# A change to a kernel

A Trainium2 kernel in raw Bass. Each change is traced through the code before it is run; then its result is given, and at the end why.

## The inputs

From the reference program:

~~~python
kernel_name = 'mk_cond_seq_d2_seqx_r8_97dd11'
~~~

The reference program's inputs, by name, type and shape:

~~~text
x: float32 [16, 128, 144]
cond_1152: float32 [16, 144]
L0_cond_W_qkv: float32 [144, 432]
L0_cond_b_qkv: float32 [432]
L0_cond_W_proj: float32 [144, 144]
L0_cond_b_proj: float32 [144]
L0_cond_W_fc1: float32 [144, 576]
L0_cond_b_fc1: float32 [576]
L0_cond_W_fc2: float32 [576, 144]
L0_cond_b_fc2: float32 [144]
L0_cond_W_ada: float32 [144, 864]
L0_cond_b_ada: float32 [864]
L1_cond_P: float32 [144, 64]
L1_cond_W: float32 [2016, 144]
L1_cond_b: float32 [2016]
~~~

## The kernel

This version passes the check below. Parts that the changes do not touch are left out, as marked.

~~~python
from contextlib import ExitStack
from math import factorial
import concourse.bass as bass
from concourse import mybir
ALU = mybir.AluOpType
ACT = mybir.ActivationFunctionType
AX = mybir.AxisListType
F32 = mybir.dt.float32
BF16 = mybir.dt.bfloat16
I32 = mybir.dt.int32
class Links:
    def __init__(self, eng, sem, apart=None):
        self.eng, self.sem, self.base, self.n, self.apart = eng, sem, 0, 0, apart
    def link(self, ins):
        self.n += 1
        ins.then_inc(self.sem, 1)
        wait(self.eng, self.sem, self.base + self.n, self.apart)
    def mark(self, ins):
        self.n += 1
        ins.then_inc(self.sem, 1)
        return self.n
# ... lines 22 to 36 left out
def wait(eng, sem, value, apart=None):
    if isinstance(value, int) and value <= 0:
        return
    eng.wait_ge(sem, value)
    if apart is not None and not isinstance(value, int):
        eng.sem_inc(apart, 1)
def adaln_block_then_rotation(nc, x, cond, W_qkv, b_qkv, W_proj, b_proj, W_fc1, b_fc1, W_fc2, b_fc2,
                              W_ada, b_ada, P, W, bvec, gates_dram, out):
    B, L, C = x.shape
    H = 16
    D = C // H
    FF = W_fc1.shape[1]
    RD = P.shape[1]
    NSK = W.shape[0]
# ... lines 51 to 54 left out
    SL = 64
    NP6 = 6 * D
    NC = B // 2
    FK = FF // 128
    FR = FF - 128 * FK
# ... lines 60 to 70 stand in the diff
        def sem(name):
            return ctx.enter_context(nc.semaphore(name))
        bank = [ctx.enter_context(nc.psum_tensor(f"bank{i}", [128, 512], F32)) for i in range(8)]
# ... lines 74 to 79 left out
        wproj = sb("wproj", [128, 4, C])
# ... lines 81 to 83 left out
        ident = sb("ident", [128, 128])
        identb = sb("identb", [128, 128], BF16)
        eye2 = sb("eye2", [128, RD])
        ones = sb("ones", [128, 32])
        halves = sb("halves", [128, 128])
        lower = sb("lower", [128, RD])
# ... lines 90 to 95 stand in the diff
        sumrow = sb("sumrow", [128, 4, 128])
        sil = sb("sil", [B, C])
        sexp = sb("sexp", [B, C])
        sT1, sT2 = sb("sT1", [C1, B]), sb("sT2", [K2, B])
# ... lines 100 to 106 left out
        hT1, hT2 = sb("hT1", [C1, 128]), sb("hT2", [128, 128])
        qk32 = sb("qk32", [128, 2, C])
        res = sb("res", [128, 2, C])
        qs = sb("qs", [128, H, SL], BF16)
        ks = sb("ks", [128, H, SL], BF16)
# ... lines 112 to 114 left out
        V = [sb(f"V{p}", [128, H, 32]) for p in range(2)]
        nmax = sb("nmax", [128, 2, 8])
        nmr = sb("nmr", [128, 2, 8])
        NM = sb("NM", [128, 2, SL], BF16)
# ... lines 119 to 124 left out
        gT = [sb(f"gT{p}", [128, FK + 1, 128]) for p in range(2)]
# ... lines 126 to 137 left out
        zm = sb("zm", [128, 1])
        cG = sb("cG", [128, RD])
        cB, c, w = sb("cB", [128, 1]), sb("c", [128, 1]), sb("w", [128, 1])
# ... lines 141 to 149 stand in the diff
        fro = sb("fro", [128, NC])
        over = sb("over", [128, NC, XSQ])
        nsc = sb("nsc", [128, NC])
        mstep = sb("mstep", [128, NC])
        flag = sb("flag", [1, 2], I32)
        s_ldc, s_lda, s_ldw, s_ldx, s_ldq, s_ldp, s_ldm, s_ldP = (
            sem(n) for n in ("s_ldc", "s_lda", "s_ldw", "s_ldx", "s_ldq", "s_ldp", "s_ldm", "s_ldP"))
# ... lines 157 to 170 stand in the diff
         s_nmT, s_NMT, s_ST, s_E, s_pv, s_on, s_proj, s_x1, s_st1) = (
            sem(n) for n in ("s_xn", "s_xnT", "s_hT", "s_qkv", "s_qk32", "s_v144", "s_V", "s_hi", "s_rest", "s_mid", "s_lo",
                             "s_QKp", "s_QKT", "s_S", "s_max", "s_nm", "s_nmT", "s_NMT", "s_ST", "s_E", "s_pv",
                             "s_on", "s_proj", "s_x1", "s_st1"))
        s_zm, s_sel, s_Grow, s_Gstep, s_root, s_Brow, s_Bstep, s_O, s_sums, s_rsum, s_div, s_pr = (
            sem(n) for n in ("s_zm", "s_sel", "s_Grow", "s_Gstep", "s_root", "s_Brow", "s_Bstep", "s_O", "s_sums", "s_rsum", "s_div", "s_pr"))
        s_diag, s_dred, s_usc, s_ETp, s_ET, s_UTp, s_UT, s_Up, s_U, s_Mp, s_M = (
            sem(n) for n in ("s_diag", "s_dred", "s_usc", "s_ETp", "s_ET", "s_UTp", "s_UT", "s_Up", "s_U", "s_Mp", "s_M"))
# ... lines 179 to 186 left out
        def within(b, first, last):
            return not isinstance(b, int) or first <= b <= last
        def normalizing(b):
            return within(b, -2, B - 3)
        def prepares(b):
            return within(b, -1, B - 2)
        def scoring(b):
            return within(b, 0, B - 1)
        def weighing(b):
# ... lines 196 to 203 stand in the diff
        PLACES = (((0, 3, 1), (3, 2, 2), (4, 1, 1)), ((2, 3, 1), (0, 2, 5), (1, 1, 1)))
        def heads_of(t, which):
# ... lines 206 to 239 left out
        def _(pool):
            lk = Links(pool, o_pool, s_apart[0])
            link = lk.link
            made = {}
            def make(ins, done):
                made[done] = made.get(done, 0) + 1
                ins.then_inc(done, 1)
                pool.wait_ge(done, made[done])
            def diagonal(t, own=slice(0, 128)):
                size = t.shape[1]
                make(nc.gpsimd.affine_select(out=t, in_=zeros[own, 0:size], compare_op=ALU.not_equal, fill=1.0,
                                             base=0, pattern=[[-1, size]], channel_multiplier=1), k_id)
            def below_diagonal(t, own, fill):
                make(nc.gpsimd.affine_select(out=t, in_=zeros[own, 0:RD], compare_op=ALU.is_ge, fill=fill,
                                             base=0, pattern=[[1, RD]], channel_multiplier=-1), k_id)
            lo, hi = slice(0, 64), slice(64, 128)
            make(nc.gpsimd.memset(zeros[:, :], 0.0), k_zero)
# ... lines 257 to 311 stand in the diff
                link(nc.gpsimd.tensor_scalar(rstd[:, :], var, EPS, None, ALU.add))
                nc.gpsimd.tensor_tensor(rstd[:, :], rstd[:, :], mhalf[:, :], ALU.pow).then_inc(done, 1)
            inverse_roots(s_var1, 1, s_rstd1)
            def rest(b, which, stack):
                wait(pool, s_hi, 2 * b + 1 + which, s_apart[0])
                wait(pool, s_lo, 2 * b, s_apart[0])
                nc.gpsimd.tensor_tensor(heads_of(res, which), heads_of(qk32, which),
                                        parts_of(stack, PLACES[which][0][0], 1, 1), ALU.subtract).then_inc(s_rest, 1)
# ... lines 320 to 323 left out
            def selector(k, n):
                wait(pool, s_Brow, k - 3, s_apart[0])
                nc.gpsimd.tensor_copy(sel[:, n, :], ident[:, bass.ds(k, 1)].to_broadcast([128, 128])).then_inc(s_sel, 1)
            def square_root(k):
                wait(pool, s_Gstep, k + 1, s_apart[0])
                at = bass.ds(k, 1)
                link(nc.gpsimd.tensor_tensor(root[:, at], rec[:, at], mhalf[:, 0:1], ALU.pow))
                nc.gpsimd.tensor_tensor(nroot2[:, at], root[:, at], mtwo[:, :], ALU.mult).then_inc(s_root, 1)
            def masked_column(k):
# ... lines 333 to 338 stand in the diff
                nc.gpsimd.tensor_copy(V[parity][:, :, 0:D], v144[:, :].rearrange("p (h d) -> p h d", h=H)).then_inc(s_V, 1)
            def added(b):
                wait(pool, s_pr, b + 2, s_apart[0])
                xb = x_all[:, bass.ds(b, 1), :].rearrange("p a c -> p (a c)")
                nc.gpsimd.tensor_tensor(xb, xb, tmp[:, :], ALU.add).then_inc(s_x1, 1)
            def attention(b, parity):
                for q in range(4):
                    if q == 3 and closing(b):
                        added(b - 2)
# ... lines 348 to 353 stand in the diff
                    if q == 1 and prepares(b):
                        low(b + 1, 0, qs)
                        low(b + 1, 1, ks)
                    if scoring(b) and not (isinstance(b, int) and b == B - 1 and q > 0):
# ... lines 358 to 372 left out
        def _(act):
            lk = Links(act, o_act)
            link = lk.link
# ... lines 376 to 382 left out
            act.wait_ge(k_pad, 1)
# ... lines 384 to 387 left out
            for n in range(4):
                wait(act, s_wTp, n + 1)
                nc.scalar.activation(wskT1[:, 504 * n:504 * n + 504], bank[2 * (n % 2)][:, 0:504], ACT.Copy).then_inc(s_wTd1, 1)
# ... lines 391 to 399 stand in the diff
                for t, m, n in ((hT1[:, :], mod1, C1), (hT2[0:C2, :], mod2, C2)):
                    nc.scalar.activation(t, src[0:n, (0 if n == C1 else 128):(128 if n == C1 else 256)], ACT.Identity,
                                         bias=m[:, row, bass.ds(b, 1)], scale=m[:, row + 1, bass.ds(b, 1)]).then_inc(done, 1)
            def attention(b, parity):
                if weighing(b):
                    act.wait_ge(s_nmT, b)
                    wait(act, s_ST, 4 * b - 4)
                    nc.scalar.activation(NMT[:, :], bank[0][:, 256:320].bitcast(BF16), ACT.Copy).then_inc(s_NMT, 1)
# ... lines 408 to 421 left out
                if closing(b):
                    act.wait_ge(s_pv, 4 * b - 4)
                    nc.scalar.activation(Osb[:, :], bank[5][:, :], ACT.Copy).then_inc(s_O, 1)
                if weighing(b):
                    exponentials(b - 1, 0)
                if prepares(b):
                    for which, stack in enumerate((qs, ks)):
                        place = PLACES[which][1]
                        wait(act, s_rest, 2 * b + 3 + which)
                        nc.scalar.activation(parts_of(stack, *place), heads_of(res, which).to_broadcast([128, H, place[1], D]),
# ... lines 432 to 441 stand in the diff
                    modulated(b + 2, s_xnT, s_hT, s_qkv, b + 2, 0, bank[0])
                if weighing(b):
                    exponentials(b - 1, 3)
            def exponentials(b, q):
                act.wait_ge(s_ST, 4 * b + q + 1)
                wait(act, s_sums, b)
                nc.scalar.activation(E[:, q, :, :].rearrange("p i t -> p (i t)"), bank[4][:, :],
                                     ACT.Exp).then_inc(s_E, 1)
            def stacks_transposed(b, parity, n):
                wait(act, s_QKp, 2 * b + n + 1)
                wait(act, s_ST, 4 * b - 6 + 2 * n)
                nc.scalar.activation(QT[parity][n][:, :, :].rearrange("p g t -> p (g t)"),
                                     bank[2][:, 0:256].bitcast(BF16), ACT.Copy).then_inc(s_QKT, 1)
                for p in range(2):
                    own = slice(64 * p, 64 * p + 64)
                    nc.scalar.activation(KT[parity][n][own, p, :, :].rearrange("p g t -> p (g t)"),
# ... lines 458 to 463 stand in the diff
                wait(act, m_fc2, b - 1)
                nc.scalar.activation(gT[parity][:, 0:FK, :].rearrange("p k t -> p (k t)"), bank[1][:, :],
                                     ACT.Gelu_apprx_tanh).then_inc(m_gT, 1)
                nc.scalar.activation(gT[parity][0:FR, FK, :], bank[2][0:FR, 0:128], ACT.Gelu_apprx_tanh).then_inc(m_gT, 1)
            def mlp(b, parity):
                if within(b, 0, B - 1):
# ... lines 470 to 472 left out
            lk.paired(mlp, 0, *MLP)
        @block.vector
        def _(dve):
            lk = Links(dve, o_dve)
            link = lk.link
# ... lines 478 to 483 stand in the diff
            nc.vector.tensor_copy(Z[:, 2 * RD:3 * RD], bank[7][:, RD:2 * RD]).then_inc(s_Z, 1)
            nc.vector.tensor_copy(Z[:, RD:2 * RD], eye2[:, :]).then_inc(s_Z, 1)
            nc.vector.tensor_copy(PT[:, :], bank[7][0:RD, 2 * RD:2 * RD + C]).then_inc(s_Z, 1)
            dve.wait_ge(s_sil, 1)
            link(TS(sexp[:, :], sexp[:, :], 1.0, None, ALU.add))
            link(nc.vector.reciprocal(sexp[:, :], sexp[:, :]))
            TT(sil[:, :], cond_sb[:, :], sexp[:, :], ALU.mult).then_inc(s_sil, 1)
            dve.wait_ge(s_sTp, 1)
            dve.wait_ge(k_id, N_ID)
# ... lines 493 to 499 left out
            for m, n, o in ((mod1, C1, 0), (mod2, C2, 64)):
# ... lines 501 to 503 left out
                TS(mm[:, :, 1, :], ps[:, :, 1, :], 1.0, None, ALU.add).then_inc(s_mod, 1)
            nc.vector.tensor_copy(gates_sb[:, :], bank[6][0:B, 128:128 + 2 * C]).then_inc(s_gsb, 1)
            dve.wait_ge(s_ldx, 64)
            for b in range(B):
                ins = nc.vector.bn_stats(stats[:, b, :], x_all[:, b, :])
            link(ins)
# ... lines 510 to 602 stand in the diff
                   mv[:, bass.ds(b, 1), 0:1].rearrange("p a c -> p (a c)"), rstd[:, bass.ds(b, 1)],
                   ALU.subtract, ALU.mult).then_inc(done, 1)
            def eliminations(k, G, B):
                if B:
                    j, jp = bass.ds(k - 1, 1), bass.ds(k - 1 + 2 * RD, 1)
# ... lines 608 to 649 left out
            def attention(b, parity):
                for q in range(4):
# ... lines 652 to 665 left out
                        divided(b - 2)
                    if q == 2 and normalizing(b):
# ... lines 668 to 673 stand in the diff
                parts = NM[:, :, 0:24].rearrange("p s (g r) -> p s g r", r=3)
                link(nc.vector.tensor_copy(parts[:, :, :, 0], nmax[:, :, :]))
                link(TT(nmr[:, :, :], nmax[:, :, :], parts[:, :, :, 0], ALU.subtract))
                link(nc.vector.tensor_copy(parts[:, :, :, 1], nmr[:, :, :]))
                TT(parts[:, :, :, 2], nmr[:, :, :], parts[:, :, :, 1], ALU.subtract).then_inc(s_nm, 1)
# ... lines 679 to 686 stand in the diff
            ins.then_inc(s_var2, 1)
            dve.wait_ge(s_diag, 2)
            nc.vector.tensor_reduce(usc[:, 0:1], dG[:, :], AX.X, ALU.add).then_inc(s_dred, 1)
            nc.vector.tensor_reduce(usc[:, 1:2], dB[:, :], AX.X, ALU.add).then_inc(s_dred, 1)
# ... lines 691 to 700 left out
            for p in range(2):
                dve.wait_ge(s_Mp, p + 1)
                for n in range(3):
                    cnt = 3 if n < 2 else 2
                    dst = M_all[:, :, :].rearrange("d (c b) n -> d c b n", b=2)[:, 3 * n:3 * n + cnt, p, :]
                    nc.vector.tensor_copy(dst, bank[2 + 3 * p + n][0:RD, 0:cnt * C].rearrange(
                        "d (c n) -> d c n", c=cnt)).then_inc(s_M, 1)
            def mlp(b, parity):
# ... lines 709 to 728 left out
                if within(b, -2, B - 3):
                    normalized(b + 2, m_xnT, m_xn)
            lk.paired(mlp, 1, *MLP)
        @block.tensor
        def _(pe):
# ... lines 734 to 739 stand in the diff
            mm(bank[7][:, 0:RD], twice(p2[:, :, :]), p2[:, 0, :], start=False, stop=True)
            mm(bank[7][:, RD:2 * RD], twice(p1[0:RD, :, :]), ident[0:RD, 0:RD], start=True, stop=True)
            mm(bank[7][0:RD, 2 * RD:2 * RD + C1], p1[:, 0, :], ident[:, :], start=True, stop=True)
            mm(bank[7][0:RD, 2 * RD + C1:2 * RD + C], p2[:, 0, :], ident[0:C2, 0:C2], start=True, stop=True).then_inc(s_Gp, 1)
            pe.wait_ge(s_sil, 2)
            pe.transpose(bank[6][0:C1, 0:B], sil[:, 0:C1], ident[0:B, 0:B])
            pe.transpose(bank[6][0:C2, B:2 * B], sil[:, C1:C], ident[0:B, 0:B]).then_inc(s_sTp, 1)
# ... lines 747 to 757 left out
            for kind, col in enumerate((0, 1, 3, 4)):
                for o, c0, n in ((0, 0, C1), (64, C1, C2)):
                    cols = slice(col * C + c0, col * C + c0 + n)
                    dst = bank[6][0:n, o + B * kind:o + B * kind + B]
                    mm(dst, wada1[:, cols], sT1[:, :], start=True, stop=False)
                    mm(dst, wada2[:, cols], sT2[:, :], start=False, stop=True)
            for n, col in enumerate((2, 5)):
                dst = bank[6][0:B, 128 + C * n:128 + C * n + C]
                mm(dst, sT1[:, :], wada1[:, col * C:col * C + C], start=True, stop=False)
                ins = mm(dst, sT2[:, :], wada2[:, col * C:col * C + C], start=False, stop=True)
            ins.then_inc(s_adaP, 1)
            pe.wait_ge(s_wTd1, 4)
            pe.wait_ge(s_wTd2, 4)
# ... lines 771 to 835 stand in the diff
                pe.transpose(bank[0][:, 0:128], xn[:, 0:C1], ident[:, :])
                pe.transpose(bank[0][0:C2, 128:256], xn[:, C1:C], ident[:, :]).then_inc(done, 1)
            def qkv(b):
# ... lines 839 to 842 left out
                mm(bank[1][:, 0:3 * C], hT2[:, :], wqkv2[:, :], start=False, stop=True).then_inc(s_qkv, 1)
            def stacks_T(b, n):
                wait(pe, s_lo, 2 * b + 2)
                wait(pe, s_QKT, 6 * b + 3 * n)
                for which, stack in enumerate((qs, ks)):
                    for g in range(4):
                        h = 2 * (4 * n + g)
                        at = 256 * which + 64 * g
# ... lines 851 to 860 left out
            def scores_T(q, b, parity):
                wait(pe, s_NMT, b + 1)
                wait(pe, s_E, 4 * b + q)
                for i in range(4):
                    dst = bank[4][:, 128 * i:128 * i + 128]
# ... lines 866 to 868 left out
            def values(q, b, parity):
# ... lines 870 to 873 left out
                for i in range(4):
                    own, cols = slice(32 * i, 32 * i + 32), slice(128 * q, 128 * q + 128)
                    ins = mm(bank[5][own, cols], V[parity][:, head(q, i), :], E[:, q, i, :], start=True, stop=True)
                ins.then_inc(s_pv, 1)
            def sums(b):
                wait(pe, s_pr, b + 1)
                for q in range(4):
                    for i in range(4):
                        own = slice(32 * i, 32 * i + 32)
# ... lines 883 to 903 left out
            def attention(b, parity):
                for q in range(4):
# ... lines 906 to 908 left out
                    if q == 0:
                        if weighing(b):
                            pe.wait_ge(s_nm, b)
                            wait(pe, s_NMT, b - 1)
                            wait(pe, s_hT, min(2 * b + 4, 2 * B) if isinstance(b, int) else 2 * b + 4)
                            pe.transpose(bank[0][:, 256:320].bitcast(BF16), NM[:, :, :].rearrange("p s n -> p (s n)"),
                                         identb[:, :]).then_inc(s_nmT, 1)
                        if prepares(b):
# ... lines 917 to 922 stand in the diff
                        B_row(k - 1, (q + 3) % 4)
                    if q == 0 and closing(b):
# ... lines 925 to 933 stand in the diff
                    if q == 1 and closing(b):
                        division(b - 2)
                    if weighing(b):
# ... lines 937 to 948 stand in the diff
            pe.wait_ge(s_ET, 2)
            pe.wait_ge(s_V, B)
            mm(bank[1][:, 0:C], twice(ET[:, :, :]), PT[:, :], start=True, stop=True).then_inc(s_UTp, 1)
# ... lines 952 to 960 stand in the diff
                    ins = mm(bank[2 + 3 * p + c // 3][0:RD, C * (c % 3):C * (c % 3) + C], Xm[own, c, :], UT[own, :],
                             start=True, stop=True)
                ins.then_inc(s_Mp, 1)
            def fc1(b):
                wait(pe, m_hT, 2 * b + 2)
                wait(pe, m_gT, 2 * b)
                for k in range(FK + 1):
                    n = 128 if k < FK else FR
                    dst = bank[1][:, 128 * k:128 * k + 128] if k < FK else bank[2][0:FR, 0:128]
# ... lines 970 to 1015 left out
def kernel(**inputs):
# ... lines 1017 to 1026 left out
    B, L, C = inputs["x"].shape
# ... lines 1028 to 1032 left out
~~~

## The check

Each version is built for the chip and then run in the instruction-level simulator with its race detector on. The run must end, and the outputs must be finite and agree with the reference within bounds. A version can fail by a data race, a semaphore race, a deadlock, NaN or inf, wrong values, a read of memory that it has not written, or a refusal by the build. The simulator fills memory that was never written with NaN and refuses most reads of bytes that still belong to an earlier tile. The race detector takes semaphore waits and drains, with what follows from them, as order. Queue order serves between TensorE's matmuls and transposes, except in the row-tile case below; on another engine it does not order a compute instruction's write after an earlier compute instruction's read, whatever the distance. It also counts as data races, when nothing orders them, two engines on one PSUM bank and 32-partition quadrant, reads included; two matmuls from different row tiles of one tiling mode into one bank and quadrant; and two Pool instructions in which different Q7 cores both read or both write the same 16 partitions, the cores being counted from each operand's start partition. A wait on an engine's compute instruction covers its earlier compute instructions. Most reads of SBUF or PSUM bytes last written under another tensor's name are refused, padding included.

## Change 1, to the kernel above

~~~diff
--- before.py
+++ after.py
@@ -60,11 +60,12 @@
     WP = 126
     WK = NSK // WP
     QB = RD // B
-    N_ID, N_ALL = 16, 31
+    N_ID, N_ALL, N_FILL = 8, 12, 20
     SQ = 4
+    DEG = 12
     THETA = 1.58
     XSQ = 12
-    assert L == 128 and NSK == RD * (RD - 1) // 2 and WP * WK == NSK and B % 2 == 0
+    assert B >= DEG + SQ and L == 128 and NSK == RD * (RD - 1) // 2 and WP * WK == NSK and B % 2 == 0
     with ExitStack() as ctx:
         def sb(name, shape, dt=F32):
             return ctx.enter_context(nc.sbuf_tensor(name, shape, dt))
@@ -90,6 +91,10 @@
         negmask = sb("negmask", [128, RD])
         headsel = sb("headsel", [128, 2, 8, 128], BF16)
         zeros = sb("zeros", [128, 128])
+        hs = sb("hs", [128, 2, 8])
+        eye8 = sb("eye8", [128, 8, RD])
+        coef = sb("coef", [128, DEG - 1])
+        ckI = sb("ckI", [128, 128])
         mhalf = sb("mhalf", [128, B])
         mtwo = sb("mtwo", [128, 1])
         sumsel = sb("sumsel", [128, 4, 32])
@@ -141,9 +146,7 @@
         dG, dB, usc = sb("dG", [128, RD]), sb("dB", [128, RD]), sb("usc", [128, 4])
         v = sb("v", [B, NSK + 1])
         A0, Bm = sb("A0", [128, NC, RD]), sb("Bm", [128, NC, RD])
-        Cm, Dm, Fm = sb("Cm", [128, NC, RD]), sb("Dm", [128, NC, RD]), sb("Fm", [128, NC, RD])
-        eo = [sb(f"eo{i}", [128, NC, 2, RD]) for i in range(3)]
-        T1 = sb("T1", [128, NC, 2, RD])
+        Dm = sb("Dm", [128, NC, RD])
         Xm = sb("Xm", [128, NC, RD])
         Ym = sb("Ym", [128, NC, RD])
         rowsq = sb("rowsq", [128, NC])
@@ -157,14 +160,13 @@
         s_gst, s_gld, s_out = sem("s_gst"), sem("s_gld"), sem("s_out")
         o_dve, o_act, o_pool = sem("o_dve"), sem("o_act"), sem("o_pool")
         s_apart = [sem(f"s_apart{i}") for i in range(4)]
-        k_id, k_zero, k_all, k_pad = sem("k_id"), sem("k_zero"), sem("k_all"), sem("k_pad")
+        k_id, k_zero, k_all, k_pad, k_fill, k_more = (sem(n) for n in ("k_id", "k_zero", "k_all", "k_pad", "k_fill", "k_more"))
         s_sil, s_sTp, s_sT, s_adaP, s_mod, s_gsb, s_wTp, s_wTd1, s_wTd2, s_vP, s_v = (
             sem(n) for n in ("s_sil", "s_sTp", "s_sT", "s_adaP", "s_mod", "s_gsb", "s_wTp", "s_wTd1", "s_wTd2", "s_vP", "s_v"))
         s_LP, s_L, s_LTp, s_B, s_rsq, s_frp, s_anyp, s_flag = (
             sem(n) for n in ("s_LP", "s_L", "s_LTp", "s_B", "s_rsq", "s_frp", "s_anyp", "s_flag"))
-        s_Bs, s_nCp, s_C, s_DFp0, s_DFp, s_DF, s_hp, s_h, s_XY, s_over, s_sqp, s_sqX, s_sqY, s_xsp, s_xs, s_xd, s_R = (
-            sem(n) for n in ("s_Bs", "s_nCp", "s_C", "s_DFp0", "s_DFp", "s_DF", "s_hp", "s_h", "s_XY", "s_over", "s_sqp",
-                             "s_sqX", "s_sqY", "s_xsp", "s_xs", "s_xd", "s_R"))
+        s_Bs, s_ck, s_typ, s_Y, s_X, s_Xp, s_xsp, s_xs, s_xd, s_R = (
+            sem(n) for n in ("s_Bs", "s_ck", "s_typ", "s_Y", "s_X", "s_Xp", "s_xsp", "s_xs", "s_xd", "s_R"))
         s_Gp, s_Z, s_var1, s_rstd1, s_var2, s_rstd2 = (
             sem(n) for n in ("s_Gp", "s_Z", "s_var1", "s_rstd1", "s_var2", "s_rstd2"))
         (s_xn, s_xnT, s_hT, s_qkv, s_qk32, s_v144, s_V, s_hi, s_rest, s_mid, s_lo, s_QKp, s_QKT, s_S, s_max, s_nm,
@@ -196,8 +198,14 @@
             return within(b, 1, B)
         def closing(b):
             return within(b, 2, B + 1)
-        ATTENTION = (-2, 2, B - 3, B + 1)
+        ATTENTION = (-2, 2, DEG - 1, B + 1)
         MLP = (-2, 4, B - 3, B + 2)
+        def only(b, step):
+            return isinstance(b, int) and b == step
+        def term(b):
+            return within(b, 2, DEG)
+        def squaring(b):
+            return isinstance(b, int) and DEG + 2 <= b < DEG + 2 + SQ
         def parts_of(stack, first, n, step):
             slots = stack[:, :, 0:NP6].rearrange("p h (s d) -> p h s d", d=D)
             return slots[:, :, first:first + (n - 1) * step + 1:step, :]
@@ -257,55 +265,35 @@
             make(nc.gpsimd.memset(wqkv2[:, :], 0.0), k_pad)
             make(nc.gpsimd.memset(wfc1b[:, :], 0.0), k_pad)
             diagonal(ident[:, :])
-            make(nc.gpsimd.memset(mhalf[:, :], -0.5), k_id)
-            make(nc.gpsimd.memset(mtwo[:, :], -2.0), k_id)
             for own in (lo, hi):
                 diagonal(eye2[own, :], own)
             for own in (lo, hi):
                 below_diagonal(negmask[own, :], own, -1.0)
-            make(nc.gpsimd.memset(sT2[:, :], 1.0), k_id)
-            make(nc.gpsimd.memset(v[:, 0:1], 0.0), k_id)
-            make(nc.gpsimd.memset(A0[:, :, :], 0.0), k_id)
-            make(nc.gpsimd.memset(ones[:, :], 1.0), k_id)
             for own in (lo, hi):
                 below_diagonal(lower[own, :], own, 1.0)
-            make(nc.gpsimd.memset(halves[:, :], 0.0), k_id)
-            make(nc.gpsimd.memset(halves[lo, 0:64], 1.0), k_id)
-            make(nc.gpsimd.memset(halves[hi, 64:128], 1.0), k_id)
-            made_id = made[k_id]
-            make(nc.gpsimd.memset(wproj[:, :, :], 0.0), k_all)
+            make(nc.gpsimd.tensor_copy(identb[:, :], ident[:, :]), k_id)
+            assert made[k_id] == N_ID
+            pool.wait_ge(k_fill, 1)
             wp = W_proj.rearrange("(a i b d) n -> i a b d n", a=2, i=4, b=2)
             for i in range(4):
                 for q in range(4):
                     pool.dma_start(wproj[32 * i:32 * i + D, q, :], wp[i, q // 2, q % 2, :, :]).then_inc(s_ldp, 16)
             pool.dma_start(wproj[D:D + 1, 0, :], b_proj.rearrange("(a n) -> a n", a=1)).then_inc(s_ldp, 16)
-            make(nc.gpsimd.tensor_copy(identb[:, :], ident[:, :]), k_all)
-            make(nc.gpsimd.memset(hT2[:, :], 1.0), k_all)
-            make(nc.gpsimd.memset(qs[:, :, :], 0.0), k_all)
-            make(nc.gpsimd.memset(ks[:, :, :], 0.0), k_all)
-            make(nc.gpsimd.memset(NM[:, :, :], 0.0), k_all)
+            pool.wait_ge(k_fill, N_FILL)
             for p in range(2):
-                make(nc.gpsimd.memset(V[p][:, :, :], 0.0), k_all)
-                make(nc.gpsimd.memset(V[p][:, :, D:D + 1], 1.0), k_all)
-            for p in range(2):
-                make(nc.gpsimd.memset(gT[p][:, FK, :], 1.0), k_all)
-            make(nc.gpsimd.memset(headsel[:, :, :, :], 0.0), k_all)
-            for p in range(2):
-                rows = headsel[:, p, :, :]
                 for n in range(3):
-                    make(nc.gpsimd.affine_select(out=rows, in_=rows, compare_op=ALU.not_equal, fill=1.0, base=-64 * p - n,
-                                                 pattern=[[-3, 8], [0, 128]], channel_multiplier=1), k_all)
+                    make(nc.gpsimd.affine_select(out=hs[:, p, :], in_=hs[:, p, :], compare_op=ALU.not_equal, fill=1.0,
+                                                 base=-64 * p - n, pattern=[[-3, 8]], channel_multiplier=1), k_all)
+            rows = sumrow[:, :, :].rearrange("p q (i r) -> p q i r", i=4)
+            make(nc.gpsimd.affine_select(out=rows, in_=rows, compare_op=ALU.not_equal, fill=1.0, base=0,
+                                         pattern=[[-1, 4], [-32, 4], [0, 32]], channel_multiplier=1), k_all)
+            make(nc.gpsimd.tensor_copy(headsel[:, :, :, :].rearrange("p a g t -> p (a g) t"),
+                                       hs[:, :, :].rearrange("p a (g t) -> p (a g) t", t=1).to_broadcast([128, 16, 128])),
+                 k_all)
             for p in range(2):
                 for n in range(2):
                     make(nc.gpsimd.memset(KT[p][n][:, :, :, :], 0.0), k_all)
-            make(nc.gpsimd.memset(sumsel[:, :, :], 1.0), k_all)
-            make(nc.gpsimd.memset(sumsel[:, :, 0:4], 0.0), k_all)
-            for q in range(4):
-                make(nc.gpsimd.memset(sumsel[:, q, q:q + 1], 1.0), k_all)
-            rows = sumrow[:, :, :].rearrange("p q (i r) -> p q i r", i=4)
-            make(nc.gpsimd.memset(sumrow[:, :, :], 0.0), k_all)
-            make(nc.gpsimd.affine_select(out=rows, in_=rows, compare_op=ALU.not_equal, fill=1.0, base=0,
-                                         pattern=[[-1, 4], [-32, 4], [0, 32]], channel_multiplier=1), k_all)
+            assert made[k_all] == N_ALL
             def inverse_roots(seen, n, done):
                 wait(pool, seen, n, s_apart[0])
                 var = mv[:, :, 1:2].rearrange("p b a -> p (b a)")
@@ -333,6 +321,9 @@
                 wait(pool, s_Bstep, k, s_apart[0])
                 nc.gpsimd.tensor_tensor(zm[:, :], Z[:, bass.ds(k + 2 * RD, 1)], negmask[:, bass.ds(k, 1)],
                                         ALU.mult).then_inc(s_zm, 1)
+            def coefficient(b):
+                nc.gpsimd.tensor_tensor(ckI[:, :], ident[:, :], coef[:, bass.ds(b - 2, 1)].to_broadcast([128, 128]),
+                                        ALU.mult).then_inc(s_ck, 1)
             def spread_values(b, parity):
                 wait(pool, s_v144, b + 1, s_apart[0])
                 wait(pool, s_pv, 4 * b - 4, s_apart[0])
@@ -348,6 +339,8 @@
                     if scoring(b):
                         square_root(QB * b + q)
                         masked_column(QB * b + q)
+                    if q == 0 and term(b):
+                        coefficient(b)
                     if q == 0 and prepares(b):
                         rest(b + 1, 0, qs)
                         rest(b + 1, 1, ks)
@@ -391,9 +384,9 @@
             for n in range(4):
                 wait(act, s_vP, n + 1)
                 nc.scalar.activation(v[:, 1 + 504 * n:505 + 504 * n], bank[n][0:B, 0:504], ACT.Copy).then_inc(s_v, 1)
-            for n in range(SQ):
-                wait(act, s_sqp, 2 * n + 2)
-                nc.scalar.activation(Ym[:, :, :].rearrange("p c n -> p (c n)"), bank[5][:, :], ACT.Copy).then_inc(s_sqY, 1)
+            def evacuated(M, bk, seen, n, done):
+                act.wait_ge(seen, n)
+                nc.scalar.activation(M[:, :, :].rearrange("p c n -> p (c n)"), bank[bk][:, :], ACT.Copy).then_inc(done, 1)
             def modulated(b, tp, done, free, freed, row, src):
                 wait(act, tp, b + 1)
                 wait(act, free, freed)
@@ -432,10 +425,17 @@
                                              ACT.Copy).then_inc(s_mid, 1)
                 if weighing(b):
                     exponentials(b - 1, 1)
+                if squaring(b):
+                    evacuated(Xm, 0, s_Xp, b - DEG - 1, s_X)
+                    evacuated(Ym, 2, s_Xp, b - DEG - 1, s_Y)
                 if prepares(b):
                     wait(act, s_V, b + 1)
                     nc.scalar.activation(v144[:, :], bank[1][:, 2 * C:3 * C], ACT.Copy).then_inc(s_v144, 1)
                     stacks_transposed(b + 1, 1 - parity, 0)
+                if term(b):
+                    evacuated(Ym, 0, s_typ, b - 1, s_Y)
+                if only(b, DEG + 1):
+                    evacuated(Xm, 0, s_typ, DEG, s_X)
                 if weighing(b):
                     exponentials(b - 1, 2)
                 if normalizing(b):
@@ -458,6 +458,7 @@
                                          bank[2][own, 256:512].bitcast(BF16), ACT.Copy).then_inc(s_QKT, 1)
             act.wait_ge(s_mod, 4)
             act.wait_ge(k_all, N_ALL)
+            act.wait_ge(k_fill, N_FILL)
             lk.paired(attention, 0, *ATTENTION)
             def gelu(b, parity):
                 wait(act, m_fc1, b + 1)
@@ -478,6 +479,37 @@
             TT, TS, STT = nc.vector.tensor_tensor, nc.vector.tensor_scalar, nc.vector.scalar_tensor_tensor
             def flat(t):
                 return t[:, :, :].rearrange("p c n -> p (c n)")
+            def fill(t, value):
+                nc.vector.memset(t, value).then_inc(k_fill, 1)
+            fill(wproj[:, :, :], 0.0)
+            fill(sT2[:, :], 1.0)
+            fill(mhalf[:, :], -0.5)
+            fill(mtwo[:, :], -2.0)
+            fill(v[:, 0:1], 0.0)
+            fill(ones[:, :], 1.0)
+            fill(A0[:, :, :], 0.0)
+            for p in range(2):
+                fill(halves[64 * p:64 * p + 64, 0:128], 0.0)
+            fill(hs[:, :, :], 0.0)
+            fill(hT2[:, :], 1.0)
+            fill(qs[:, :, :], 0.0)
+            fill(ks[:, :, :], 0.0)
+            fill(NM[:, :, :], 0.0)
+            for p in range(2):
+                fill(V[p][:, :, :], 0.0)
+                fill(gT[p][:, FK, :], 1.0)
+            fill(sumsel[:, :, :], 1.0)
+            fill(sumrow[:, :, :], 0.0)
+            for k in range(DEG - 1):
+                lk.mark(nc.vector.memset(coef[:, k:k + 1], 1.0 / factorial(DEG - 2 - k)))
+            dve.wait_ge(k_fill, N_FILL)
+            for p in range(2):
+                lk.mark(nc.vector.memset(V[p][:, :, D:D + 1], 1.0))
+                lk.mark(nc.vector.memset(halves[64 * p:64 * p + 64, 64 * p:64 * p + 64], 1.0))
+            link(nc.vector.memset(sumsel[:, :, 0:4], 0.0))
+            for q in range(4):
+                ins = nc.vector.memset(sumsel[:, q, q:q + 1], 1.0)
+            link(ins)
             dve.wait_ge(k_id, N_ID)
             dve.wait_ge(s_Gp, 1)
             nc.vector.tensor_copy(Z[:, 0:RD], bank[7][:, 0:RD]).then_inc(s_Z, 1)
@@ -510,93 +542,62 @@
             for b in range(B):
                 ins = nc.vector.bn_aggr(mv[:, b, :], stats[:, b, :])
             ins.then_inc(s_var1, 1)
-            dve.wait_ge(k_id, N_ID)
-            dve.wait_ge(s_LP, 1)
-            TT(A0[:, :, 0:RD - 1].rearrange("p c i -> p i c"),
-               bank[4][:, 0:(RD - 1) * NC].rearrange("p (i c) -> p i c", c=NC),
-               lower[:, 0:RD - 1].rearrange("p (i a) -> p i a", a=1).to_broadcast([128, RD - 1, NC]),
-               ALU.mult).then_inc(s_L, 1)
-            dve.wait_ge(s_LTp, 1)
-            dve.wait_ge(s_L, 1)
-            link(TT(flat(Bm), flat(A0), bank[0][:, :], ALU.subtract))
-            link(TT(flat(A0), flat(Bm), flat(Bm), ALU.mult))
-            nc.vector.tensor_reduce(rowsq[:, :], A0[:, :, :], AX.X, ALU.add).then_inc(s_rsq, 1)
-            dve.wait_ge(s_frp, 1)
-            link(nc.vector.tensor_copy(fro[:, :], bank[1][:, 0:NC]))
-            for i in range(XSQ):
-                ins = TS(over[:, :, i], fro[:, :], 2 * (THETA * 2 ** (SQ + i)) ** 2, 0.5 ** (i + 1), ALU.is_gt, ALU.mult)
-            link(ins)
-            link(nc.vector.tensor_reduce(nsc[:, :], over[:, :, :], AX.X, ALU.add))
-            link(TS(nsc[:, :], nsc[:, :], -(0.5 ** SQ), 0.5 ** SQ, ALU.mult, ALU.add))
-            TT(Bm[:, :, :], Bm[:, :, :], nsc[:, :].rearrange("p (c a) -> p c a", a=1).to_broadcast([128, NC, RD]),
-               ALU.mult).then_inc(s_Bs, 1)
-            dve.wait_ge(s_Bs, 1)
+            link(nc.vector.tensor_copy(eye8[:, :, :], eye2[:, :].rearrange("p (a n) -> p a n", a=1).to_broadcast([128, 8, RD])))
+            dve.sem_inc(k_more, 1)
+            def triangles():
+                dve.wait_ge(s_LP, 1)
+                TT(A0[:, :, 0:RD - 1].rearrange("p c i -> p i c"),
+                   bank[4][:, 0:(RD - 1) * NC].rearrange("p (i c) -> p i c", c=NC),
+                   lower[:, 0:RD - 1].rearrange("p (i a) -> p i a", a=1).to_broadcast([128, RD - 1, NC]),
+                   ALU.mult).then_inc(s_L, 1)
+            def generator():
+                dve.wait_ge(s_LTp, 1)
+                link(TT(flat(Bm), flat(A0), bank[6][:, :], ALU.subtract))
+                link(TT(flat(A0), flat(Bm), flat(Bm), ALU.mult))
+                nc.vector.tensor_reduce(rowsq[:, :], A0[:, :, :], AX.X, ALU.add).then_inc(s_rsq, 1)
             eye_c = eye2[:, :].rearrange("p (a n) -> p a n", a=1).to_broadcast([128, NC, RD])
-            def ev(i):
-                return eo[i][:, :, 0, :]
-            def od(i):
-                return eo[i][:, :, 1, :]
-            dve.wait_ge(s_nCp, 1)
-            nc.vector.tensor_copy(flat(Cm), bank[0][:, :]).then_inc(s_C, 1)
-            dve.wait_ge(s_C, 1)
-            for i in range(3):
-                if i < 2:
-                    ins = TS(ev(i), eye_c, 1.0 / factorial(4 * i), None, ALU.mult)
-                else:
-                    ins = TS(ev(i), eye_c, 1.0 / factorial(8), None, ALU.mult)
-            link(ins)
-            for i in range(3):
-                ins = STT(ev(i), Cm[:, :, :], -1.0 / factorial(4 * i + 2), ev(i), ALU.mult, ALU.add)
-            link(ins)
-            dve.wait_ge(s_DFp, 1)
-            link(nc.vector.tensor_copy(flat(Dm), bank[1][:, :]))
-            nc.vector.tensor_copy(flat(Fm), bank[2][:, :]).then_inc(s_DF, 1)
-            for i in range(3):
-                ins = TS(od(i), Bm[:, :, :], 1.0 / factorial(4 * i + 1), None, ALU.mult)
-            link(ins)
-            for i in range(3):
-                ins = STT(od(i), Dm[:, :, :], -1.0 / factorial(4 * i + 3), od(i), ALU.mult, ALU.add)
-            dve.wait_ge(s_DF, 1)
-            link(ins)
-            STT(ev(2), Fm[:, :, :], 1.0 / factorial(12), ev(2), ALU.mult, ALU.add).then_inc(s_DF, 1)
-            def halfbank(n):
-                return bank[4 + n][:, :].rearrange("p (c e n) -> p c e n", c=NC // 2, e=2)
-            for step, (dst, add) in enumerate(((T1, eo[1]), (eo[0], eo[0]))):
-                for n in range(2):
-                    cs = slice(n * NC // 2, (n + 1) * NC // 2)
-                    wait(dve, s_hp, 2 * step + n + 1)
-                    TT(dst[:, cs, :, :], halfbank(n), add[:, cs, :, :], ALU.add).then_inc(s_h, 1)
-            dve.wait_ge(s_h, 4)
-            TT(Xm[:, :, :], ev(0), od(0), ALU.add).then_inc(s_XY, 1)
-            TT(Ym[:, :, :], ev(0), od(0), ALU.subtract).then_inc(s_XY, 1)
-            for n in range(SQ):
-                wait(dve, s_sqp, 2 * n + 2)
-                nc.vector.tensor_copy(flat(Xm), bank[4][:, :]).then_inc(s_sqX, 1)
-            dve.wait_ge(s_anyp, 1)
-            link(nc.vector.tensor_reduce(nsc[0:32, 0:1], bank[1][0:32, NC:2 * NC], AX.X, ALU.add))
-            nc.vector.tensor_copy(flag[0:1, 0:1], nsc[0:1, 0:1]).then_inc(s_flag, 1)
-            dve.wait_ge(s_flag, 1)
-            dve.wait_ge(s_sqY, SQ)
-            dve.wait_ge(s_sqX, SQ)
-            more_squarings = dve.value_load(flag[0:1, 0:1])
-            with dve.If(more_squarings > 0):
-                with dve.Fori(0, XSQ) as i:
-                    wait(dve, s_xsp, i + 1)
-                    take, keep = mstep[:, :], nsc[:, :]
-                    o = over[:, :, bass.ds(i, 1)].rearrange("p c a -> p (c a)")
-                    TS(take, o, 0.0, None, ALU.is_gt).then_inc(s_xd, 1)
-                    TS(keep, o, 0.0, None, ALU.is_equal).then_inc(s_xd, 1)
-                    wait(dve, s_xd, 8 * i + 2)
-                    tb, kb = (t.rearrange("p (c a) -> p c a", a=1).to_broadcast([128, NC, RD]) for t in (take, keep))
-                    for M, bk, T in ((Xm, 4, A0), (Ym, 5, Dm)):
-                        TT(T[:, :, :], bank[bk][:, :].rearrange("p (c n) -> p c n", c=NC), tb, ALU.mult).then_inc(s_xd, 1)
-                        TT(M[:, :, :], M[:, :, :], kb, ALU.mult).then_inc(s_xd, 1)
-                    wait(dve, s_xd, 8 * i + 6)
-                    TT(flat(Xm), flat(Xm), flat(A0), ALU.add).then_inc(s_xd, 1)
-                    TT(flat(Ym), flat(Ym), flat(Dm), ALU.add).then_inc(s_xd, 1)
-                    wait(dve, s_xd, 8 * i + 8)
-                    dve.sem_inc(s_xs, 1)
-            TT(Xm[:, :, :], Xm[:, :, :], eye_c, ALU.subtract).then_inc(s_R, 1)
+            def scaled():
+                dve.wait_ge(s_frp, 1)
+                link(nc.vector.tensor_copy(fro[:, :], bank[6][:, 0:NC]))
+                for i in range(XSQ):
+                    ins = TS(over[:, :, i], fro[:, :], 2 * (THETA * 2 ** (SQ + i)) ** 2, 0.5 ** (i + 1), ALU.is_gt, ALU.mult)
+                link(ins)
+                link(nc.vector.tensor_reduce(nsc[:, :], over[:, :, :], AX.X, ALU.add))
+                link(TS(nsc[:, :], nsc[:, :], -(0.5 ** SQ), 0.5 ** SQ, ALU.mult, ALU.add))
+                TT(Bm[:, :, :], Bm[:, :, :], nsc[:, :].rearrange("p (c a) -> p c a", a=1).to_broadcast([128, NC, RD]),
+                   ALU.mult).then_inc(s_Bs, 1)
+                dve.wait_ge(s_Bs, 1)
+                link(TS(flat(Ym), flat(Bm), -1.0 / factorial(DEG), None, ALU.mult))
+                STT(Ym[:, :, :], eye_c, 1.0 / factorial(DEG - 1), Ym[:, :, :], ALU.mult, ALU.add).then_inc(s_Y, 1)
+            def any_over():
+                dve.wait_ge(s_anyp, 1)
+                link(nc.vector.tensor_reduce(nsc[0:32, 0:1], bank[6][0:32, NC:2 * NC], AX.X, ALU.add))
+                nc.vector.tensor_copy(flag[0:1, 0:1], nsc[0:1, 0:1]).then_inc(s_flag, 1)
+                dve.wait_ge(s_flag, 1)
+                dve.sem_inc(s_pr, 1)
+            def more_squarings_then_R():
+                dve.wait_ge(s_flag, 1)
+                dve.wait_ge(s_Y, DEG + SQ)
+                dve.wait_ge(s_X, 1 + SQ)
+                more_squarings = dve.value_load(flag[0:1, 0:1])
+                with dve.If(more_squarings > 0):
+                    with dve.Fori(0, XSQ) as i:
+                        wait(dve, s_xsp, i + 1)
+                        take, keep = mstep[:, :], nsc[:, :]
+                        o = over[:, :, bass.ds(i, 1)].rearrange("p c a -> p (c a)")
+                        TS(take, o, 0.0, None, ALU.is_gt).then_inc(s_xd, 1)
+                        TS(keep, o, 0.0, None, ALU.is_equal).then_inc(s_xd, 1)
+                        wait(dve, s_xd, 8 * i + 2)
+                        tb, kb = (t.rearrange("p (c a) -> p c a", a=1).to_broadcast([128, NC, RD]) for t in (take, keep))
+                        for M, bk, T in ((Xm, 4, A0), (Ym, 5, Dm)):
+                            TT(T[:, :, :], bank[bk][:, :].rearrange("p (c n) -> p c n", c=NC), tb, ALU.mult).then_inc(s_xd, 1)
+                            TT(M[:, :, :], M[:, :, :], kb, ALU.mult).then_inc(s_xd, 1)
+                        wait(dve, s_xd, 8 * i + 6)
+                        TT(flat(Xm), flat(Xm), flat(A0), ALU.add).then_inc(s_xd, 1)
+                        TT(flat(Ym), flat(Ym), flat(Dm), ALU.add).then_inc(s_xd, 1)
+                        wait(dve, s_xd, 8 * i + 8)
+                        dve.sem_inc(s_xs, 1)
+                TT(Xm[:, :, :], Xm[:, :, :], eye_c, ALU.subtract).then_inc(s_R, 1)
             def normalized(b, free, done):
                 wait(dve, free, b)
                 TS(xn[:, :], x_all[:, bass.ds(b, 1), :].rearrange("p a c -> p (a c)"),
@@ -668,6 +669,14 @@
                         normalized(b + 2, s_xnT, s_xn)
                     if q == 3 and closing(b):
                         statistics(b - 2)
+                    if q == 3 and only(b, 0):
+                        triangles()
+                    if q == 0 and only(b, 1):
+                        generator()
+                    if q == 2 and only(b, 1):
+                        scaled()
+                    if q == 3 and only(b, 1):
+                        any_over()
             def maxima_parts(b):
                 dve.wait_ge(s_max, 4 * b + 4)
                 wait(dve, s_nmT, b)
@@ -679,8 +688,8 @@
             dve.wait_ge(s_rstd1, 1)
             dve.wait_ge(k_all, N_ALL)
             dve.wait_ge(s_gld, 16)
-            dve.sem_inc(s_pr, 1)
             lk.paired(attention, 3 + 7 * 4, *ATTENTION)
+            more_squarings_then_R()
             dve.wait_ge(s_st1, B)
             for b in range(B):
                 ins = nc.vector.bn_aggr(mv[:, b, :], stats[:, b, :])
@@ -734,6 +743,7 @@
             mm = nc.tensor.matmul
             pe.wait_ge(s_ldP, 64)
             pe.wait_ge(k_id, N_ID)
+            pe.wait_ge(k_fill, N_FILL)
             def twice(t):
                 return t.rearrange("p a n -> p (a n)")
             mm(bank[7][:, 0:RD], twice(p1[:, :, :]), p1[:, 0, :], start=True, stop=False)
@@ -771,65 +781,43 @@
             for n in range(4):
                 mm(bank[n][0:B, 0:504], sT1[:, :], wskT1[:, 504 * n:504 * n + 504], start=True, stop=False)
                 mm(bank[n][0:B, 0:504], sT2[:, :], wskT2[:, 504 * n:504 * n + 504], start=False, stop=True).then_inc(s_vP, 1)
-            pe.wait_ge(s_v, 4)
-            for i in range(RD - 1):
-                at = (RD - 1) * i - i * (i - 1) // 2 - i
-                for p in range(2):
-                    ins = mm(bank[4][64 * p:64 * p + RD, NC * i:NC * i + NC], v[:, at:at + RD],
-                             ident[0:B, p:B:2], start=True, stop=True)
-            ins.then_inc(s_LP, 1)
             def both(c):
                 for p in range(2):
                     yield slice(64 * p, 64 * p + 64), slice(RD * c, RD * c + RD)
-            def product(bk, lhs, rhs, done):
+            def product(bk, lhs, rhs):
                 for c in range(NC):
                     for own, cols in both(c):
                         ins = mm(bank[bk][own, cols], lhs[own, c, :], rhs[own, c, :], start=True, stop=True)
+                return ins
+            def windows(first, last):
+                for i in range(first, last):
+                    at = (RD - 1) * i - i * (i - 1) // 2 - i
+                    for p in range(2):
+                        ins = mm(bank[4][64 * p:64 * p + RD, NC * i:NC * i + NC], v[:, at:at + RD],
+                                 ident[0:B, p:B:2], start=True, stop=True)
+                if last == RD - 1:
+                    ins.then_inc(s_LP, 1)
+            def matrices_T(M, bk, done):
+                for c in range(NC):
+                    for own, cols in both(c):
+                        ins = mm(bank[bk][own, cols], M[own, c, :], eye2[own, :], start=True, stop=True)
                 ins.then_inc(done, 1)
-            pe.wait_ge(s_L, 1)
-            for c in range(NC):
-                for own, cols in both(c):
-                    ins = mm(bank[0][own, cols], A0[own, c, :], eye2[own, :], start=True, stop=True)
-            ins.then_inc(s_LTp, 1)
-            pe.wait_ge(s_rsq, 1)
-            mm(bank[1][:, 0:NC], halves[:, :], rowsq[:, :], start=True, stop=True).then_inc(s_frp, 1)
-            pe.wait_ge(s_Bs, 1)
-            product(0, Bm, Bm, s_nCp)
-            pe.wait_ge(s_C, 1)
-            product(1, Cm, Bm, s_DFp0)
-            product(2, Cm, Cm, s_DFp)
-            pe.wait_ge(s_DF, 2)
-            for step, src in enumerate((eo[2], T1)):
-                for n in range(2):
-                    if step:
-                        pe.wait_ge(s_h, 2)
-                    for c in range(NC // 2):
-                        for p in range(2):
-                            own = slice(64 * p, 64 * p + 64)
-                            cc = n * NC // 2 + c
-                            ins = mm(bank[4 + n][own, 128 * c:128 * c + 128], Fm[own, cc, :],
-                                     src[own, cc, :, :].rearrange("p e n -> p (e n)"), start=True, stop=True)
-                    ins.then_inc(s_hp, 1)
-            pe.wait_ge(s_XY, 2)
-            for n in range(SQ):
-                wait(pe, s_sqX, n)
-                wait(pe, s_sqY, n)
-                product(4, Ym, Xm, s_sqp)
-                product(5, Xm, Ym, s_sqp)
-            mm(bank[1][0:32, NC:2 * NC], ones[:, :], over[:, :, 0], start=True, stop=True).then_inc(s_anyp, 1)
-            pe.wait_ge(s_flag, 1)
-            more_squarings = pe.value_load(flag[0:1, 0:1])
-            with pe.If(more_squarings > 0):
-                pe.wait_ge(s_sqX, SQ)
-                pe.wait_ge(s_sqY, SQ)
-                pe.sem_inc(s_xs, 1)
-                with pe.Fori(0, XSQ) as i:
-                    wait(pe, s_xs, i + 1, s_apart[1])
-                    for c in range(NC):
-                        for own, cols in both(c):
-                            mm(bank[4][own, cols], Ym[own, c, :], Xm[own, c, :], start=True, stop=True)
-                            ins = mm(bank[5][own, cols], Xm[own, c, :], Ym[own, c, :], start=True, stop=True)
-                    ins.then_inc(s_xsp, 1)
+            def horner(b):
+                pe.wait_ge(s_ck, b - 1)
+                pe.wait_ge(s_Y, b - 1)
+                wait(pe, s_NMT, b)
+                mm(bank[0][:, :], ckI[:, :], eye8[:, :, :].rearrange("p c n -> p (c n)"), start=True, stop=False)
+                for c in range(NC):
+                    for own, cols in both(c):
+                        ins = mm(bank[0][own, cols], Bm[own, c, :], Ym[own, c, :], start=False, stop=(c == NC - 1))
+                ins.then_inc(s_typ, 1)
+            def squared(b):
+                pe.wait_ge(s_X, b - DEG - 1)
+                pe.wait_ge(s_Y, b - 2)
+                wait(pe, s_NMT, min(b, B))
+                wait(pe, s_QKT, min(6 * b + 6, 6 * B))
+                product(0, Ym, Xm)
+                product(2, Xm, Ym).then_inc(s_Xp, 1)
             def transposed(b, src_ready, done, free, freed):
                 wait(pe, src_ready, b + 1)
                 wait(pe, free, freed)
@@ -917,6 +905,10 @@
                             qkv(b + 1)
                         if scoring(b):
                             stacks_T(b, 1)
+                        if only(b, 1):
+                            pe.wait_ge(s_L, 1)
+                            pe.wait_ge(s_gsb, 1)
+                            matrices_T(A0, 6, s_LTp)
                     if scoring(b):
                         G_row(k, q)
                     if (scoring(b) or q == 0 and within(b, 0, B)) and not (isinstance(b, int) and k == 0):
@@ -925,9 +917,15 @@
                         values(3, b - 2, parity)
                         sums(b - 2)
                     if q == 2 and prepares(b):
+                        if squaring(b):
+                            pe.wait_ge(s_Y, b - 1)
                         stacks_T(b + 1, 0)
                     if q == 3 and normalizing(b):
                         wait(pe, s_NMT, b)
+                        if term(b):
+                            pe.wait_ge(s_Y, b)
+                        if only(b, DEG + 1):
+                            pe.wait_ge(s_X, 1)
                         transposed(b + 2, s_xn, s_xnT, s_hT, 2 * b + 4)
                     if q and weighing(b):
                         values(q - 1, b - 1, 1 - parity)
@@ -937,12 +935,44 @@
                         scores_T(q, b - 1, 1 - parity)
                     if q == 2 and closing(b):
                         projection(b - 2)
+                    if only(b, 0):
+                        windows(16 * q, min(16 * q + 16, RD - 1))
+                    if q == 1 and term(b):
+                        horner(b)
+                    if q == 1 and only(b, DEG + 1):
+                        pe.wait_ge(s_Y, DEG)
+                        pe.wait_ge(s_NMT, b)
+                        matrices_T(Ym, 0, s_typ)
+                    if q == 1 and squaring(b):
+                        squared(b)
+                    if q == 1 and only(b, 1):
+                        pe.wait_ge(s_rsq, 1)
+                        mm(bank[6][:, 0:NC], halves[:, :], rowsq[:, :], start=True, stop=True).then_inc(s_frp, 1)
+                    if q == 3 and only(b, 1):
+                        pe.wait_ge(s_Bs, 1)
+                        mm(bank[6][0:32, NC:2 * NC], ones[:, :], over[:, :, 0], start=True, stop=True).then_inc(s_anyp, 1)
             pe.wait_ge(s_ldq, 48)
             pe.wait_ge(k_all, N_ALL)
-            pe.wait_ge(s_R, 1)
+            pe.wait_ge(k_more, 1)
+            pe.wait_ge(s_v, 4)
             pe.wait_ge(s_Z, 4)
             pe.wait_ge(s_ldp, 16 * 17)
             paired(pe, attention, *ATTENTION)
+            pe.wait_ge(s_flag, 1)
+            pe.wait_ge(s_X, 1 + SQ)
+            pe.wait_ge(s_Y, DEG + SQ)
+            pe.wait_ge(s_E, 4 * B)
+            pe.wait_ge(s_O, B)
+            more_squarings = pe.value_load(flag[0:1, 0:1])
+            with pe.If(more_squarings > 0):
+                pe.sem_inc(s_xs, 1)
+                with pe.Fori(0, XSQ) as i:
+                    wait(pe, s_xs, i + 1, s_apart[1])
+                    for c in range(NC):
+                        for own, cols in both(c):
+                            mm(bank[4][own, cols], Ym[own, c, :], Xm[own, c, :], start=True, stop=True)
+                            ins = mm(bank[5][own, cols], Xm[own, c, :], Ym[own, c, :], start=True, stop=True)
+                    ins.then_inc(s_xsp, 1)
             pe.wait_ge(s_Bstep, RD)
             pe.wait_ge(s_NMT, B)
             pe.transpose(bank[0][0:RD, 0:RD], Z[0:RD, RD:2 * RD], ident[0:RD, 0:RD]).then_inc(s_ETp, 1)
@@ -952,9 +982,8 @@
             pe.wait_ge(s_UT, 1)
             pe.transpose(bank[1][:, 0:RD], UT[0:RD, 0:C1], ident[0:RD, 0:RD])
             pe.transpose(bank[1][0:C2, RD:2 * RD], UT[0:RD, C1:C], ident[0:RD, 0:RD]).then_inc(s_Up, 1)
-            pe.wait_ge(s_E, 4 * B)
-            pe.wait_ge(s_O, B)
             pe.wait_ge(s_pr, B + 1)
+            pe.wait_ge(s_R, 1)
             for p in range(2):
                 own = slice(64 * p, 64 * p + 64)
                 for c in range(NC):
~~~

### Trace

1. Inventory, in diff order.
 - Constants: N_ID 8, N_ALL 12, N_FILL 20, DEG 12, and an assert on B.
 - Buffers: hs, eye8, coef and ckI are new. Cm, Fm, eo and T1 are gone.
 - Semaphores: k_fill, k_more, s_ck, s_typ, s_Y, s_X and s_Xp are new.
 - ATTENTION's third entry becomes DEG - 1. Predicates only, term and squaring are new.
 - Pool: most memsets leave, hs/headsel are built differently, coefficient(b) is new.
 - ACT: evacuated() copies bank 0 or 2 to Ym/Xm inside attention, plus a k_fill wait.
 - DVE: fills, coef, eye8, then triangles/generator/scaled/any_over at steps 0 and 1. s_pr's first increment moves to step 1, and s_R comes after attention.
 - PE: windows (bank 4), matrices_T (banks 6, 0), horner (bank 0), squared (banks 0, 2), norm sums (bank 6). The extra squarings and the s_R wait move after attention.

2. Counts. k_id: ident 1, eye2 2, negmask 2, lower 2, identb 1 = 8. k_fill: wproj, sT2, mhalf, mtwo, v, ones, A0 = 7; halves 2 = 9; hs, hT2, qs, ks, NM = 14; V and gT for two p = 18; sumsel, sumrow = 20. k_all: hs selects 6, sumrow 1, headsel 1, KT 4 = 12. All match.

3. Do fills precede their users? wproj is the first fill, so `pool.wait_ge(k_fill, 1)` covers the DMAs. Pool, ACT and PE all wait for N_FILL before attention, and Pool's selects follow the same wait. The V ones column and the halves ones come after DVE's own `wait_ge(k_fill, N_FILL)`. PE later waits on s_Z and k_more, which DVE raises after them. coef is written before s_var1, which Pool waits for in inverse_roots. eye8 is linked before `sem_inc(k_more, 1)`, so that sequencer increment follows a completion wait. Startup has no cycle: DVE fills wait on nobody.

4. Loop split. The printed `DEG + 2` squarings must end at B+1, with B = 16 the reading that fits v's [B, ...] use, QB = 4 and NC = 8 (RD = 64, 512 columns). Dynamic steps were 2..13 (12 of them) and become 2..11 (10, still paired); 12..17 are static. For a dynamic b, term is true and only/squaring false, which is right for 2..11. Step 12 is a static term, 13 transposes, 14..17 square. The body of paired is left out; the extra links in static step 1 go through lk.n like any other.

5. Bank 4. Windows write 16 columns groups per q at step 0, the last being windows(48, 63), which raises s_LP. The last window reads v columns 1953..2016, inside 2017. DVE reads in triangles, raising s_L. scores_T first writes bank 4 at step 1 q 0; the `pe.wait_ge(s_L, 1)` stands earlier in that q. Closed.

6. Steps 0 and 1 on bank 6. PE waits s_L and s_gsb, transposes A0, raises s_LTp. DVE's removed own wait on s_L is implied by s_LTp. generator gives s_rsq; PE q 1 writes columns 0:8; DVE q 2 copies them, then s_Bs; PE q 3 writes columns 8:16; DVE any_over reads. Every alternation has a wait. sums(0) at step 2 waits s_pr >= 1, now raised only after s_flag, so later users of bank 6 behind sums are held. G_row and B_row's banks are left out, so nothing is claimed on them.

7. Horner on bank 0. Step 2: PE q 0 waited s_hT 8, so modulated(3) has read bank 0. `wait(pe, s_NMT, b)` closes NMT's read. s_ck >= 1 and s_Y >= 1 hold from Pool and scaled. s_typ becomes 1; ACT copies to Ym, s_Y 2. q 3 waits s_Y >= 2 before transposed. Step 7: needs s_Y 6, raises s_typ 6, s_Y 7. Step 12: s_typ 11, s_Y 12. Step 13: matrices_T gives s_typ 12 and s_X 1, awaited before transposed(15). The first matmul starts over the full bank; the others accumulate on disjoint columns with both halves in separate quadrants, so the Trainium skill's PSUM page on has_written bits is respected.

8. Does coefficient(b) overwrite ckI while horner(b-1) reads? It has no wait of its own. Just before it, `square_root(QB * b + q)` waits s_Gstep >= 4b+1. Elimination 4b needs PE's G_row(4b), issued after horner(b-1), and the TensorE skill page says matmuls complete in order. Thus the read is over.

9. Algebra. Bm is antisymmetric, so lhsT = Bm gives -B·Y. Y starts as I/11! - B/12!; coef index b-2 runs 1/10! to 1/0! for b = 2..12. The result is exp(-B), and its transpose is X. `product(0, Ym, Xm)` is X², `product(2, Xm, Ym)` is Y². Four squarings match the 0.5**SQ scale. With THETA 1.58 the tail is about 382/6.2e9, or 6e-8.

10. Squarings. Step 14: s_X >= 1, s_Y >= 12, s_QKT >= 90 before banks 0 and 2. ACT copies both, s_X 2, s_Y 13; PE q 2 waits s_Y 13 before stacks_T(15, 0). Step 15: s_X 2, s_Y 13, s_QKT 96. Is bank 0 free for NM's transpose at step 16 q 0, with no s_X wait? scores_T(3, 14) in step 15 waited s_E >= 59, ACT's exponentials(14, 2), which ACT runs after evacuating Xm and Ym. Closed by that wait. Step 17: s_X 4, s_Y 15. Finals: s_X 5, s_Y 16, as awaited.

11. Deadlock. In a dynamic step ACT evacuates Ym after stacks_transposed(b+1, 0), needing PE's q 2 work; PE waits s_Y >= b only at q 3. At step 14, ACT waits s_Xp after exponentials(b-1, 1), whose scores PE issued before squared. The s_QKT wait needs stacks_transposed(b, ., 1); its call is in left-out lines, and stacks_T(b, 1) is sent at q 0. No cycle shows.

12. Tail. PE waits s_E 64 and s_O 16 before the conditional loop uses banks 4 and 5. DVE's final write of Xm follows s_X 5, itself behind s_Xp 4. PE's s_Mp matmuls wait s_R and s_pr. s_Y has two raisers, but ACT's depend on DVE's, so no wait is met two ways. SBUF shrinks.

13. Weighing. Nothing printed fails. The riskiest new access is squaring's use of bank 0 against the NM transpose at step 16, closed by `wait(pe, s_E, 4 * b + q)`; next is ckI's rewrite, closed by s_Gstep. Residual doubt lies with the hidden banks of G_row, B_row and projection. The forecast is a pass.

Verdict before the run: it passes the check (chance of passing: 80 in 100).

### Result

The version passed the check.

## Why change 1 passed

A near version deadlocked:

~~~text
DeadlockException: Deadlock detected!
simulate(): machine quiescent with 9 timeline(s) still parked — deadlock:
  Core 0: PE waits for ACT, ACT waits for PE.
  The program has branches, so an instruction said to be still to come may never run.
  Core 0: PE is stuck at I-4507 (EventSemaphore, just before kernel.py:824): s_Y (Sem146) is 12 and must be >= 13. ACT I-1323 (Activation, kernel.py:389) would add 1, but comes 25 instructions after I-1286, where ACT is stuck; 3 more instructions would add to it.
[cut]
~~~

From that version to this one:

~~~diff
--- before.py
+++ after.py
@@ -923,5 +923,6 @@
                     if q == 3 and normalizing(b):
                         wait(pe, s_NMT, b)
-                        wait(pe, s_Y, b)
+                        if term(b):
+                            pe.wait_ge(s_Y, b)
                         if only(b, DEG + 1):
                             pe.wait_ge(s_X, 1)
~~~

The most fragile place is PE's q 3 gate before `transposed(b + 2, ...)` in bank 0. The code's counts decide it. With B = 16, `normalizing(b)` covers -2 to 13, while `term(b)` covers 2 to 12.

DVE raises `s_Y` once in `scaled()`. ACT then raises it once for each of the 11 terms, so it stands at 12 after step 12. Step 13 evacuates the transpose into `Xm` and raises `s_X`, not `s_Y`. The next increment of `s_Y` is in step 14, from `evacuated(Ym, 2, s_Xp, b - DEG - 1, s_Y)`.

The near version's `wait(pe, s_Y, b)` therefore asked for 13 in step 13. Its message says exactly that: `s_Y` is 12 and must be >= 13, the ACT instruction that would add 1 lies 25 instructions beyond where ACT is stuck, and 3 more would add to it. Those are the four squarings. ACT I-1286 is likely the step 13 `modulated` wait on `s_xnT`, which PE had yet to raise.

In this version `if term(b):` drops that wait in step 13. `if only(b, DEG + 1): pe.wait_ge(s_X, 1)` still keeps PE from overwriting bank 0 before ACT has read it. In steps 2 to 12 the wait on b is met by that step's own evacuation.

The trace in hindsight. The forecast was right. Step 7 decided it: it carries `s_Y` to 12 at step 12 and notes that step 13 yields "s_X 1, awaited before transposed(15)". Step 11 adds that ACT's evacuation needs only PE's q 2 work while PE waits at q 3; it did not recount `s_Y` for step 13, where `term(b)` is false.

The recount agrees: `s_typ` 12, final `s_X` 5 and `s_Y` 16, and `s_E` >= 59 before step 16.

Step 4 rested on the left-out body of `paired`, step 6 set aside the hidden banks of `G_row` and `B_row`, and step 11 relied on an unprinted call of `stacks_transposed`. The pass settles all three for the simulator's checks; no chip run is shown.

To carry over. When a semaphore wait indexed by the loop step gates a reused bank, compare the range of steps that wait with the range that increment, and test the first step after the increments pause or move to another semaphore.
